# A change to a kernel

A Trainium2 kernel in raw Bass. Each change is traced through the code before it is run; then its result is given, and at the end why.

## The inputs

The reference program's inputs, by name, type and shape:

~~~text
x: float32 [2, 256, 512]
ctx_4096: float32 [2, 512, 512]
L0_attn_Wq: float32 [512, 4096]
L0_attn_bq: float32 [4096]
L0_attn_Wk: float32 [512, 4096]
L0_attn_bk: float32 [4096]
L0_attn_Wv: float32 [512, 4096]
L0_attn_bv: float32 [4096]
L0_attn_Wo: float32 [4096, 512]
L0_attn_bo: float32 [512]
L0_attn_gq: float32 [4096]
L0_attn_gk: float32 [4096]
L0_xattn_x1_scale: float32 [1]
L0_xattn_x1_zp: float32 [1]
L0_xattn_x2_scale: float32 [1]
L0_xattn_x2_zp: float32 [1]
L0_ffn_base_W: float32 [512, 512]
L0_ffn_base_b: float32 [512]
L0_ffn_router_W: float32 [15, 512]
L0_ffn_router_b: float32 [15]
L0_ffn_A: float32 [8, 16, 512]
L0_ffn_B: float32 [8, 512, 16]
L0_ffn_expert_map: int32 [15]
~~~

## The kernel

This version passes the check below. Parts that the changes do not touch are left out, as marked.

~~~python
from contextlib import ExitStack
import concourse.bass as bass
from concourse import mybir
F32 = mybir.dt.float32
F32R = mybir.dt.float32r
BF16 = mybir.dt.bfloat16
I32 = mybir.dt.int32
ALU = mybir.AluOpType
ACT = mybir.ActivationFunctionType
AX = mybir.AxisListType
P = 128
B, S, D = 2, 256, 512
T = B * S
NT = T // P
NC = D // P
SKV = 512
NH, DH = 32, 128
NP = NH // 2
NS = 2 * NH
PW = 2 * DH
INNER = NH * DH
NE, RK, NR = 8, 16, 15
RA = P + NR + 1
EPS_LN, EPS_RMS = 1e-5, 1e-6
ROUND = 12582912.0
MID = 128.0
QMIN, QMAX = 0.0, 255.0
U1 = 2 * NH
def decoder_layer(nc, x, ctx_t, wk, wq, wv, wo, bk, bq, bv, bo, gk, gq, qscal, ra_w, base_b, router_b, bm_w,
                  expert_map, out):
    st = ExitStack()
    with st:
# ... lines 33 to 46 left out
        def here(name, shape, dt, at=None):
            return place(name, shape, dt, at)[0]
        xnt_hi = here("xnt_hi", [P, NC, T], F32R)
        xnt_lo = here("xnt_lo", [P, NC, T], F32R)
        k_all, k_at = place("k_all", [P, NH, T], F32)
        q_all, q_at = place("q_all", [P, NH, T], F32)
        v_hi, vh_at = place("v_hi", [P, 2, NT, PW], F32R)
        v_lo, vl_at = place("v_lo", [P, 2, NT, PW], F32R)
        k_hi, kh_at = place("k_hi", [P, T], F32R)
        k_lo, kl_at = place("k_lo", [P, T], F32R)
# ... lines 57 to 60 left out
        o_hi = here("o_hi", [P, T], F32R)
        o_lo = here("o_lo", [P, T], F32R)
        wo_hi = here("wo_hi", [P, D], F32R)
        wo_lo = here("wo_lo", [P, D], F32R)
        raw, raw_at = place("raw", [P, 4, 512], F32)
# ... lines 66 to 73 left out
        bv_c = here("bv_c", [P, NH], F32)
# ... lines 75 to 91 left out
        acc_k = here("acc_k", [P, T], F32, vh_at + half)
        acc_q = here("acc_q", [P, T], F32, vh_at + half + 2048)
        rkb = here("rkb", [P, T], F32, vl_at + half)
        diag = here("diag", [P, NT, P], F32, vl_at + half + 2048)
        square = here("square", [P, 2, T], F32, pt_at)
        xin = here("xin", [P, NT, D], F32, q_at + (NH - NT) * T * 4)
# ... lines 98 to 111 stand in the diff
        corr = here("corr", [P, B, SKV], F32, q_at + 8 * KS)
        hw = here("hw", [P, NT, P], F32, q_at + 10 * KS)
        ones_b = here("ones_b", [P, P], BF16, q_at + 11 * KS)
        small_at = q_at + 12 * KS
        emf = here("emf", [P, NR], F32, small_at)
        onehot = here("onehot", [P, NE, NR], F32, small_at + 128)
        logit = here("logit", [P, NT, NR], F32, small_at + 1024)
        pr = here("pr", [P, NT, NR], F32, small_at + 1536)
        top8 = here("top8", [P, NT, 8], F32, small_at + 2048)
        cut = here("cut", [P, NT, NR], F32, small_at + 2304)
        kept = here("kept", [P, NT, NR], F32, small_at + 2560)
        spread = here("spread", [P, NT, NE, NR], F32, small_at + 3072)
        gate = here("gate", [P, NT, NE], F32, small_at + 5120)
        fsm = here("fsm", [P, 3 * NT], F32, small_at + 5376)
        cs = here("cs", [P, NT], F32, small_at + 5888)
        cm = here("cm", [P, NT], F32, small_at + 5952)
# ... lines 128 to 137 stand in the diff
        p_v = bank("p_v", [P, 2, PW])
        p_s = bank("p_s", [P, 2, S])
        p_t = bank("p_t", [P, 2, S])
        p_o = bank("p_o", [P, T])
        p_rows = [p_v, p_s, p_t, p_o]
        p_flat = [p_v[:].rearrange("p a b -> p (a b)"), p_s[:].rearrange("p a b -> p (a b)"),
                  p_t[:].rearrange("p a b -> p (a b)"), p_o[:]]
# ... lines 145 to 154 left out
        w_hi_done = sem("w_hi_done")
# ... lines 156 to 169 left out
        scores_ready = sem("scores_ready")
# ... lines 171 to 178 left out
        pv_done = sem("pv_done")
        o_hi_done = sem("o_hi_done")
        o_lo_done = sem("o_lo_done")
# ... lines 182 to 185 left out
        tail_landed = [sem(f"tail_landed{n}") for n in range(8)]
        stored = sem("stored")
        quarter = sem("quarter")
# ... lines 189 to 192 left out
        t_ctxq = sem("t_ctxq")
        t_col = sem("t_col")
        t_corr = sem("t_corr")
# ... lines 196 to 208 left out
        t_hi = sem("t_hi")
        t_lo = sem("t_lo")
# ... lines 211 to 216 left out
        t_onehot = sem("t_onehot")
# ... lines 218 to 233 left out
        def _(sp):
            for t in range(NT):
                sp.dma_start(xin[:, t, :], x[t]).then_inc(x_landed[t], 16)
            for r in range(4):
                sp.dma_start(raw[:, r, :], wk[r]).then_inc(w_landed[r], 16)
            for dst, src in ((bk_c, bk), (bq_c, bq), (bv_c, bv), (g_c, gk), (gq_c, gq)):
                sp.dma_start(dst[:], src).then_inc(const_landed, 16)
            def load_heads(w, i, before):
                for r in range(4):
                    sp.wait_ge(w_lo_dve, before + 4 * i + r - 3)
                    sp.dma_start(raw[:, r, :], w[bass.ds(4 * i + r, 1)].rearrange("a p n -> (a p) n")
                                 ).then_inc(w_landed[r], 16)
            with sp.Fori(1, NH // 4) as i:
                load_heads(wk, i, 0)
            with sp.Fori(0, NH // 4) as i:
                load_heads(wq, i, NH)
            def load_wv(pair, c, n):
                sp.dma_start(raw[:, n, :], wv[bass.ds(2 * pair + c, 1)].rearrange("a p n -> (a p) n")
                             ).then_inc(w_landed[n], 16)
            def load_wo(h):
                sp.dma_start(raw[:, 1, :], wo[bass.ds(h, 1)].rearrange("a p n -> (a p) n")
                             ).then_inc(w_landed[1], 16)
            for n in range(4):
                sp.wait_ge(w_lo_dve, U1 - 3 + n if n < 2 else U1 + n - 1)
                load_wv(n // 2, n % 2, n % 2)
            def pair_loads(p):
                for j in range(4):
                    if isinstance(p, int) and p == 0 and j < 2:
                        sp.wait_ge(w_lo_dve, U1 + 3 + j)
                    else:
                        sp.wait_ge(w_lo_pool, 4 * p + j - 1)
                    if j % 2:
                        load_wo(2 * p + j // 2)
# ... lines 267 to 298 stand in the diff
                pe.wait_ge(t_corr, 1)
            for c in range(NC):
                mm = pe.matmul(p_flat[0], ones_b[:], ctx_q[:, b * NC + c, :], start=(c == 0), stop=(c == NC - 1))
            mm.then_inc(t_col, 1)
        def start_product(pe, t):
            if t >= 2:
                pe.wait_ge(t_tmp, t - 1)
            pe.matmul(p_flat[t % 2], ident[:], corr[:, t // 2, :], start=True, stop=False)
        def transpose_q1(pe, t):
# ... lines 308 to 310 left out
            for c in range(NC):
                mm = pe.transpose(p_flat[2 + t % 2].bitcast(BF16)[:, c * P:(c + 1) * P],
                                  q1[:, t, c * P:(c + 1) * P], ident_b[:])
            mm.then_inc(t_q1t, 1)
        def quant_product(pe, t):
            pe.wait_ge(t_q1t_out, t + 1)
            for c in range(NC):
                pe.matmul(p_flat[t % 2], q1t[:, t, c, :], ctx_q[:, t // 2 * NC + c, :], start=False,
                          stop=(c == NC - 1))
            for c in range(NC):
                mm = pe.matmul(p_flat[2 + t % 2][:, 511:512], q1t[:, t, c, :], ones_b[:, 0:1],
                               start=(c == 0), stop=(c == NC - 1))
            mm.then_inc(t_qq, 1)
        def transpose_x3(pe, t):
            pe.wait_ge(t_xn, t + 1)
            for c in range(NC):
                mm = pe.transpose(acc[t][:, c * P:(c + 1) * P], xn[:, t, c * P:(c + 1) * P], ident[:])
            mm.then_inc(t_x3t, 1)
        def low_rank(pe, t):
            pe.wait_ge(t_x3lo, t + 1)
            if t == 0:
                pe.wait_ge(t_lo, 1)
            hi = ra_hi[:].rearrange("p (c n) -> p c n", c=NC)
            lo = ra_lo[:].rearrange("p (c n) -> p c n", c=NC)
            tt = slice(t * P, (t + 1) * P)
            dst = acc[t][:, 0:RA]
            for c in range(NC):
                pe.matmul(dst, xnt_hi[:, c, tt], hi[:, c, :], start=(c == 0), stop=False)
                pe.matmul(dst, xnt_hi[:, c, tt], lo[:, c, :], start=False, stop=False)
                mm = pe.matmul(dst, xnt_lo[:, c, tt], hi[:, c, :], start=False, stop=(c == NC - 1))
            mm.then_inc(t_ra, 1)
        def base_out(pe, t):
            tt = slice(t * P, (t + 1) * P)
            if t == 0:
                pe.wait_ge(w_lo_pool, NS)
                pe.wait_ge(t_tmp, NT)
            for g in range(2):
                hi, lo = pair_parts(g)
                dst = p_flat[t][:, g * PW:(g + 1) * PW]
                for c in range(NC):
                    pe.matmul(dst, xnt_hi[:, c, tt], hi[:, c, :], start=(g == 0 and c == 0), stop=False,
                              skip_group_check=True)
# ... lines 353 to 355 left out
        def _(pe):
            pe.wait_ge(consts_made, 1)
            for t in range(NT):
                pe.wait_ge(ln_done, t + 1)
                for c in range(NC):
                    mm = pe.transpose(acc[t][:, c * P:(c + 1) * P], xin[:, t, c * P:(c + 1) * P], ident[:])
                mm.then_inc(xt_ready, 1)
            def project(i, r, before):
# ... lines 364 to 369 left out
                for c in range(NC):
                    pe.matmul(acc[n][:], hi[:, c, :], xnt_hi[:, c, :], start=(c == 0), stop=False)
                    pe.matmul(acc[n][:], lo[:, c, :], xnt_hi[:, c, :], start=False, stop=False)
                    mm = pe.matmul(acc[n][:], hi[:, c, :], xnt_lo[:, c, :], start=False, stop=(c == NC - 1))
                mm.then_inc(proj_ready, 1)
            def sum_squares(sums, dst, n):
                pe.wait_ge(summed, n)
                for t in range(NT):
                    mm = pe.matmul(dst[:, t:t + 1], sums[:, t * P:(t + 1) * P], ones[:, 0:1],
                                   start=True, stop=True)
                mm.then_inc(ssq_ready, 1)
# ... lines 381 to 397 left out
            def scores(h, b):
# ... lines 399 to 404 left out
                for a in range(2):
# ... lines 406 to 408 left out
                    mm = pe.matmul(p_s[:, a, :], q_hi[:, qa], k_lo[:, kb], start=False, stop=True)
                mm.then_inc(scores_ready, 1)
            def transpose_probs(s, b):
                pe.wait_ge(p_normed, s + 1)
                for m in range(2):
                    for a in range(2):
                        mm = pe.transpose(p_t[:, m, a * P:(a + 1) * P],
                                          probs[:, b, a, m * P:(m + 1) * P], ident[:])
                mm.then_inc(pt_ready, 1)
            def v_tile(pair, t, par, by, split):
                if t == 0:
                    pe.wait_ge(by, split)
                e = 2 * pair + t // 2
                if t % 2 == 0 and not (isinstance(e, int) and e == 0):
                    pe.wait_ge(v_lo_done, e)
                hi, lo = pair_parts(par)
                tt = slice(t * P, (t + 1) * P)
                for c in range(NC):
                    pe.matmul(p_v[:, t % 2, :], xnt_hi[:, c, tt], hi[:, c, :], start=(c == 0), stop=False)
                    pe.matmul(p_v[:, t % 2, :], xnt_hi[:, c, tt], lo[:, c, :], start=False, stop=False)
                    mm = pe.matmul(p_v[:, t % 2, :], xnt_lo[:, c, tt], hi[:, c, :], start=False,
                                   stop=(c == NC - 1))
# ... lines 431 to 456 stand in the diff
                mm.then_inc(pv_done, 1)
            def pair(p, par, first=False, last=False):
                for j in range(4):
                    b = j % 2
                    h = 2 * p + j // 2
                    s = 2 * h + b
                    if not (last and j == 3):
                        scores(h + b, 1 - b)
                    transpose_probs(s, b)
                    if not last:
                        if first:
# ... lines 468 to 484 stand in the diff
            sum_squares(acc_q, p_flat[2], U1)
            v_tile(0, 2, 0, w_lo_dve, U1 + 2)
# ... lines 487 to 500 stand in the diff
            transpose_q1(pe, 1)
            quant_product(pe, 0)
            quant_product(pe, 1)
            transpose_q1(pe, 2)
            start_product(pe, 2)
            transpose_q1(pe, 3)
            start_product(pe, 3)
            quant_product(pe, 2)
            quant_product(pe, 3)
# ... lines 510 to 521 stand in the diff
            pe.wait_ge(t_hw, 1)
            for t in range(NT):
                mm = pe.transpose(acc[0][:, t * P:(t + 1) * P], hw[:, t, :], ident[:])
            mm.then_inc(t_hwt, 1)
            pe.wait_ge(t_lo, 2)
            pe.wait_ge(t_hwlo, 1)
            for t in range(NT):
                y = p_flat[t]
                pe.matmul(y, hwt_hi[:, t, :], bm_hi[:], start=False, stop=False, skip_group_check=True)
                pe.matmul(y, hwt_lo[:, t, :], bm_hi[:], start=False, stop=False, skip_group_check=True)
                pe.matmul(y, hwt_hi[:, t, :], bm_lo[:], start=False, stop=True, skip_group_check=True
                          ).then_inc(t_y, 1)
        @block.scalar
        def _(act):
            for t in range(NT):
                act.wait_ge(xt_ready, t + 1)
                act.copy(xnt_hi[:, :, t * P:(t + 1) * P], acc[t][:].rearrange("p (c n) -> p c n", c=NC)
                         ).then_inc(xt_hi, 1)
            def weights_hi(i, r, before, landed):
                u = before + 4 * i + r
                act.wait_ge(w_landed[r], 16 * (landed + i + 1))
                if not (isinstance(u, int) and u < 2):
                    act.wait_ge(proj_ready, u - 1)
                act.copy(w_hi[:, r % 2, 0:NC * DH], raw[:, r, :]).then_inc(w_hi_done, 1)
# ... lines 546 to 574 left out
            def pair_weights_hi(n, buf, half_, landed):
                act.wait_ge(w_landed[n], 16 * (NH // 2 + landed))
                act.copy(w_hi[:, buf, half_ * 512:(half_ + 1) * 512], raw[:, n, :]).then_inc(w_hi_done, 1)
            def split_k_hi(h):
                act.copy(k_hi[:], head(k_all, h)).then_inc(kq_hi, 1)
            def split_q_hi(h):
                act.copy(q_hi[:], head(q_all, h)).then_inc(kq_hi, 1)
            def v_half_hi(pair, e, par):
                act.wait_ge(v_ready, 2 * pair + e + 1)
                act.copy(v_hi[:, par, 2 * e:2 * e + 2, :], p_v[:]).then_inc(v_hi_done, 1)
            def exps(h, b):
                s = 2 * h + b
                act.wait_ge(nb_done, s + 1)
                for a in range(2):
                    act.activation(probs[:, b, a, :], p_s[:, a, :], ACT.Exp, bias=nbias[:, b, a:a + 1],
                                   scale=rq_t[:, 2 * b + a:2 * b + a + 1], accum_out=rsum[:, b, a:a + 1]
# ... lines 591 to 596 left out
            pair_weights_hi(0, 0, 0, 1)
            pair_weights_hi(1, 0, 1, 1)
            take(NH // 4 - 1, 2, NH, q_all, bq_c)
            take(NH // 4 - 1, 3, NH, q_all, bq_c)
            pair_weights_hi(0, 1, 0, 2)
            v_half_hi(0, 0, 0)
# ... lines 603 to 608 stand in the diff
                    h = 2 * p + j // 2
                    s = 2 * h + b
                    if b == 0 and not (isinstance(h, int) and h == 0):
                        act.wait_ge(pv_done, 2 * h)
                        act.activation(o_hi[:], p_o[:], ACT.Identity, bias=column(bv_c, h - 1)
                                       ).then_inc(o_hi_done, 1)
                    if b == 0 and not (last and j == 2):
# ... lines 616 to 621 stand in the diff
                        exps(h + b, 1 - b)
                    if b == 1 and not last:
# ... lines 624 to 648 stand in the diff
                               ).then_inc(t_lin, 1)
            def q1_out(t):
                act.wait_ge(t_q1t, t + 1)
                act.copy(q1t[:, t, :, :].rearrange("p c n -> p (c n)"), p_flat[2 + t % 2].bitcast(BF16)[:, 0:D]
                         ).then_inc(t_q1t_out, 1)
            def scaled(t):
                act.wait_ge(t_qq, t + 1)
                act.activation(rsd[:, t:t + 1], p_flat[2 + t % 2][:, 511:512], ACT.Copy, scale=qc[:, 5:6]
                               ).then_inc(t_rsd, 1)
                act.wait_ge(t_rsd, t + 1)
                act.activation(xn[:, t, :], p_flat[t % 2], ACT.Identity, scale=qc[:, 2:3], bias=rsd[:, t:t + 1]
                               ).then_inc(t_tmp, 1)
            def normalise(t):
                act.wait_ge(t_coef, 3 + t)
                act.activation(xn[:, t, :], x_res[:, t, :], ACT.Identity, scale=rstd[:, t:t + 1],
                               bias=cb[:, t:t + 1]).then_inc(t_xn, 1)
            def x3_hi(t):
# ... lines 666 to 675 stand in the diff
                q1_out(t)
            for t in (2, 3):
                linear(t)
            for t in (0, 1):
                scaled(t)
            for t in (2, 3):
# ... lines 682 to 695 left out
            act.copy(hwt_hi[:].rearrange("p t n -> p (t n)"), acc[0][:]).then_inc(t_hwhi, 1)
        @block.gpsimd
        def _(pool):
            made = sem("made")
            pool.memset(ident[:], 0.0).then_inc(made, 1)
            pool.memset(mhalf[:], -0.5).then_inc(made, 1)
            pool.memset(ones[:], 1.0).then_inc(made, 1)
            pool.memset(acc_k[:], 0.0).then_inc(made, 1)
            pool.memset(acc_q[:], 0.0).then_inc(made, 1)
            pool.wait_ge(made, 5)
# ... lines 706 to 713 left out
            def add_square(i, r, before, sums):
# ... lines 715 to 718 left out
                pool.tensor_tensor(sums[:], sums[:], square[:, r % 2, :], ALU.add).then_inc(summed, 1)
            for r in range(4):
                add_square(0, r, 0, acc_k)
            with pool.Fori(1, NH // 4) as i:
# ... lines 723 to 728 left out
            with pool.Fori(1, NH // 4) as i:
                for r in range(4):
                    add_square(i, r, NH, acc_q)
            def chunk_lo(dst, hi, slot, n):
                pool.wait_ge(w_hi_done, U1 + n + 1)
                pool.tensor_tensor(dst, raw[:, slot, :], hi, ALU.subtract).then_inc(w_lo_pool, 1)
            def pair_chunk_lo(buf, half_, slot, n):
                cols = slice(half_ * 512, (half_ + 1) * 512)
                chunk_lo(w_lo[:, buf, cols], w_hi[:, buf, cols], slot, n)
            def split_kq_lo(h):
                pool.wait_ge(kq_hi, 2 * h + 1)
                pool.tensor_tensor(k_lo[:], head(k_all, h), k_hi[:], ALU.subtract).then_inc(kq_lo, 1)
                pool.wait_ge(kq_hi, 2 * h + 2)
# ... lines 742 to 747 stand in the diff
                    if j % 2 == 0 and not (last and j == 2):
                        split_kq_lo(h + 1)
                    if j % 2:
# ... lines 751 to 780 stand in the diff
            pool.wait_ge(tail_landed[5], 16)
            for t in range(NT):
                pool.wait_ge(t_xn, t + 1)
                pool.tensor_tensor(x_res[:, t, :], x_res[:, t, :], bb_b[:], ALU.add).then_inc(t_xbb, 1)
        @block.vector
        def _(dve):
            links = 0
            def link(ins):
                nonlocal links
                links += 1
                ins.then_inc(chain, 1)
                dve.wait_ge(chain, links)
            def variance(src, t, ready):
                link(dve.bn_stats(stats[:, t, :], src))
                link(dve.bn_aggr(mv[:, t, :], stats[:, t, :]))
                dve.tensor_scalar(vare[:, t:t + 1], mv[:, t, 1:2], EPS_LN, None, ALU.add).then_inc(ready, 1)
            for t in range(NT):
                dve.wait_ge(x_landed[t], 16)
                variance(xin[:, t, :], t, ln_var)
                if t >= 1:
                    dve.wait_ge(gpow, t)
                    dve.tensor_scalar(xin[:, t - 1, :], xin[:, t - 1, :], mv[:, t - 1, 0:1], rstd[:, t - 1:t],
                                      ALU.subtract, ALU.mult).then_inc(ln_done, 1)
            dve.wait_ge(gpow, NT)
            dve.tensor_scalar(xin[:, NT - 1, :], xin[:, NT - 1, :], mv[:, NT - 1, 0:1], rstd[:, NT - 1:NT],
                              ALU.subtract, ALU.mult).then_inc(ln_done, 1)
            for t in range(NT):
                dve.wait_ge(xt_hi, t + 1)
                tt = slice(t * P, (t + 1) * P)
                dve.tensor_tensor(xnt_lo[:, :, tt], acc[t][:].rearrange("p (c n) -> p c n", c=NC),
                                  xnt_hi[:, :, tt], ALU.subtract).then_inc(xt_lo, 1)
            def weights_lo(i, r, before):
                dve.wait_ge(w_hi_done, before + 4 * i + r + 1)
# ... lines 814 to 816 left out
            def norm_k(i, r):
                h = 4 * i + r
                dve.scalar_tensor_tensor(out=head(k_all, h), in0=head(k_all, h), scalar=column(g_c, h),
                                         in1=rkb[:], op0=ALU.mult, op1=ALU.mult).then_inc(k_normed, 1)
# ... lines 821 to 837 left out
            for t in range(NT):
                dve.tensor_scalar(diag[:, t, :], ident[:], rk_t[:, t:t + 1], None, ALU.mult).then_inc(diag_made, 1)
# ... lines 840 to 848 left out
            def slot_max(h, b):
                s = 2 * h + b
                dve.wait_ge(scores_ready, s + 1)
# ... lines 852 to 863 left out
            def v_half_lo(pair, e, par):
                dve.wait_ge(v_hi_done, 2 * pair + e + 1)
                dve.tensor_tensor(v_lo[:, par, 2 * e:2 * e + 2, :], p_v[:], v_hi[:, par, 2 * e:2 * e + 2, :],
                                  ALU.subtract).then_inc(v_lo_done, 1)
            def out_lo(h):
                dve.wait_ge(o_hi_done, h + 1)
                dve.scalar_tensor_tensor(out=o_lo[:], in0=p_o[:], scalar=column(bv_c, h), in1=o_hi[:],
                                         op0=ALU.add, op1=ALU.subtract).then_inc(o_lo_done, 1)
            def first_pairs_lo(n):
                dve.wait_ge(w_hi_done, U1 + n + 1)
                cols = slice(n % 2 * 512, n % 2 * 512 + 512)
                dve.tensor_tensor(w_lo[:, n // 2, cols], raw[:, n % 2, :], w_hi[:, n // 2, cols], ALU.subtract
                                  ).then_inc(w_lo_dve, 1)
            dve.wait_ge(kq_hi, 2)
            dve.tensor_tensor(k_lo[:], k_all[:, 0, :], k_hi[:], ALU.subtract).then_inc(kq_lo, 1)
            dve.tensor_tensor(q_lo[:], q_all[:, 0, :], q_hi[:], ALU.subtract).then_inc(kq_lo, 1)
            first_pairs_lo(0)
            first_pairs_lo(1)
            first_pairs_lo(2)
            v_half_lo(0, 0, 0)
            mean_squares(p_flat[2], 2)
            first_pairs_lo(3)
            dve.wait_ge(rms_pow, 2)
# ... lines 887 to 893 stand in the diff
                    s = 2 * h + b
                    end = last and j == 3
                    if not end:
# ... lines 897 to 928 stand in the diff
            dve.reciprocal(qc[:, 0:1], qs_b[:, 0:1])
            dve.reciprocal(qc[:, 1:2], qs_b[:, 2:3])
            dve.tensor_tensor(qc[:, 2:3], qs_b[:, 0:1], qs_b[:, 2:3], ALU.mult)
            dve.tensor_scalar(qc[:, 3:4], qs_b[:, 1:2], -1.0, MID, ALU.mult, ALU.add)
            link(dve.tensor_scalar(qc[:, 4:5], qs_b[:, 3:4], -1.0, MID, ALU.mult, ALU.add))
            dve.tensor_tensor(qc[:, 5:6], qc[:, 4:5], qc[:, 2:3], ALU.mult)
# ... lines 935 to 942 stand in the diff
                ins.then_inc(chain, 1)
# ... lines 944 to 957 stand in the diff
            def pair_coefficients(g):
                a = slice(2 * g, 2 * g + 2)
                dve.wait_ge(t_pow, g + 1)
                link(dve.tensor_scalar(cs[:, a], rstd[:, a], qc[:, 0:1], None, ALU.mult))
                link(dve.tensor_tensor(cm[:, a], mv[:, a, 0], cs[:, a], ALU.mult))
                dve.tensor_scalar(cb[:, a], cm[:, a], -1.0, qs_b[:, 1:2], ALU.mult, ALU.add).then_inc(t_coef, 1)
            def quantise(t0):
                n = [0, 0]
                for k in range(2):
                    t = t0 + k
                    dve.wait_ge(t_lin, t + 1)
                    n[k] = later(dve.tensor_scalar(xn[:, t, :], xn[:, t, :], QMIN, QMAX, ALU.max, ALU.min))
                    if k == 1:
                        done(n[0])
                        dve.tensor_scalar(q1[:, t0, :], xn[:, t0, :], ROUND, ROUND + MID, ALU.add, ALU.subtract
                                          ).then_inc(t_q1, 1)
                done(n[1])
                dve.tensor_scalar(q1[:, t0 + 1, :], xn[:, t0 + 1, :], ROUND, ROUND + MID, ALU.add, ALU.subtract
                                  ).then_inc(t_q1, 1)
            def second_sum(t):
                dve.wait_ge(t_tmp, t + 1)
                dve.tensor_tensor(x_res[:, t, :], acc[t][:], xn[:, t, :], ALU.add).then_inc(t_x2, 1)
            def stats3(t):
                dve.wait_ge(t_x2, t + 1)
                return later(dve.bn_stats(stats[:, t, :], x_res[:, t, :]))
            def variance3(t, n):
                done(n)
                link(dve.bn_aggr(mv[:, t, :], stats[:, t, :]))
                dve.tensor_scalar(vare[:, t:t + 1], mv[:, t, 1:2], EPS_LN, None, ALU.add).then_inc(t_var, 1)
            def bias3(t):
                dve.wait_ge(t_pow, 3 + t)
                dve.scalar_tensor_tensor(out=cb[:, t:t + 1], in0=mv[:, t, 0:1], scalar=-1.0,
                                         in1=rstd[:, t:t + 1], op0=ALU.mult, op1=ALU.mult).then_inc(t_coef, 1)
            def x3_lo(t):
                dve.wait_ge(t_x3hi, t + 1)
# ... lines 993 to 1000 stand in the diff
            quantise(2)
            second_sum(0)
            n = stats3(0)
            second_sum(1)
            variance3(0, n)
# ... lines 1006 to 1021 left out
            dve.wait_ge(tail_landed[6], 16)
# ... lines 1023 to 1029 left out
            dve.tensor_tensor(logit[:], logit[:], wide(fsm[:, 0:NT]), ALU.subtract).then_inc(t_sub, 1)
# ... lines 1031 to 1043 left out
            dve.wait_ge(t_onehot, 1)
# ... lines 1045 to 1049 left out
            for t in range(NT):
                ins = dve.scalar_tensor_tensor(out=hw[:, t, :].rearrange("p (e r) -> p e r", e=NE),
# ... lines 1052 to 1054 left out
            ins.then_inc(t_hw, 1)
            dve.wait_ge(t_hwhi, 1)
            dve.tensor_tensor(hwt_lo[:].rearrange("p t n -> p (t n)"), acc[0][:],
                              hwt_hi[:].rearrange("p t n -> p (t n)"), ALU.subtract).then_inc(t_hwlo, 1)
            for t in range(NT):
                dve.wait_ge(t_xbb, t + 1)
                dve.wait_ge(t_y, t + 1)
                dve.tensor_tensor(xn[:, t, :], p_flat[t], x_res[:, t, :], ALU.add).then_inc(t_out, 1)
# ... lines 1063 to 1106 left out
~~~

## The check

Each version is built for the chip and then run in the instruction-level simulator with its race detector on. The run must end, and the outputs must be finite and agree with the reference within bounds. A version can fail by a data race, a semaphore race, a deadlock, NaN or inf, wrong values, a read of memory that it has not written, or a refusal by the build. The simulator fills memory that was never written with NaN and refuses most reads of bytes that still belong to an earlier tile. The race detector takes semaphore waits and drains, with what follows from them, as order. Queue order serves between TensorE's matmuls and transposes, except in the row-tile case below; on another engine it does not order a compute instruction's write after an earlier compute instruction's read, whatever the distance. It also counts as data races, when nothing orders them, two engines on one PSUM bank and 32-partition quadrant, reads included; two matmuls from different row tiles of one tiling mode into one bank and quadrant; and two Pool instructions in which different Q7 cores both read or both write the same 16 partitions, the cores being counted from each operand's start partition. A wait on an engine's compute instruction covers its earlier compute instructions. Most reads of SBUF or PSUM bytes last written under another tensor's name are refused, padding included.

## Change 1, to the kernel above

~~~diff
--- before.py
+++ after.py
@@ -98,14 +98,14 @@
         KS = T * 4
         x_res = here("x_res", [P, NT, D], F32, k_at)
         ctx_f = here("ctx_f", [P, B * NC, SKV], F32, k_at + 4 * KS)
-        ctx_q = here("ctx_q", [P, B * NC, SKV], BF16, k_at + 12 * KS)
+        rb_b = here("rb_b", [P, NR], F32, k_at + 12 * KS)
+        em_i = here("em_i", [P, NR], I32, k_at + 12 * KS + 64)
+        qs_b = here("qs_b", [P, 4], F32, k_at + 12 * KS + 128)
+        bo_b = here("bo_b", [P, D], F32, k_at + 13 * KS)
+        bb_b = here("bb_b", [P, D], F32, k_at + 14 * KS)
+        bm_f = here("bm_f", [P, D], F32, k_at + 15 * KS)
         ra_f = here("ra_f", [P, NC * RA], F32, k_at + 16 * KS)
-        bm_f = here("bm_f", [P, D], F32, k_at + 18 * KS)
-        bo_b = here("bo_b", [P, D], F32, k_at + 19 * KS)
-        bb_b = here("bb_b", [P, D], F32, k_at + 20 * KS)
-        rb_b = here("rb_b", [P, NR], F32, k_at + 21 * KS)
-        em_i = here("em_i", [P, NR], I32, k_at + 21 * KS + 64)
-        qs_b = here("qs_b", [P, 4], F32, k_at + 21 * KS + 128)
+        ctx_q = here("ctx_q", [P, B * NC, SKV], BF16, k_at + 18 * KS)
         xn = here("xn", [P, NT, D], F32, q_at)
         q1 = here("q1", [P, NT, D], BF16, q_at + 4 * KS)
         q1t = here("q1t", [P, NT, NC, P], BF16, q_at + 6 * KS)
@@ -128,10 +128,14 @@
         cb = here("cb", [P, NT], F32, small_at + 6016)
         rsd = here("rsd", [P, NT], F32, small_at + 5632)
         qc = here("qc", [P, 8], F32, small_at + 5760)
-        ra_hi = here("ra_hi", [P, NC * RA], F32R, vh_at)
-        ra_lo = here("ra_lo", [P, NC * RA], F32R, vl_at)
-        bm_hi = here("bm_hi", [P, D], F32R, kh_at)
-        bm_lo = here("bm_lo", [P, D], F32R, kl_at)
+        ra_hi = here("ra_hi", [P, NC * RA], F32R, q_at + 16 * KS)
+        ra_lo = here("ra_lo", [P, NC * RA], F32R, q_at + 18 * KS)
+        bm_hi = here("bm_hi", [P, D], F32R, q_at + 20 * KS)
+        bm_lo = here("bm_lo", [P, D], F32R, q_at + 21 * KS)
+        wo_last_hi = here("wo_last_hi", [P, D], F32R, q_at + 22 * KS)
+        wo_last_lo = here("wo_last_lo", [P, D], F32R, q_at + 23 * KS)
+        o_last_hi = here("o_last_hi", [P, T], F32R, q_at + 24 * KS)
+        o_last_lo = here("o_last_lo", [P, T], F32R, q_at + 25 * KS)
         hwt_hi = here("hwt_hi", [P, NT, P], F32R, qh_at)
         hwt_lo = here("hwt_lo", [P, NT, P], F32R, ql_at)
         acc = [bank(f"acc{t}", [P, D]) for t in range(NT)]
@@ -267,32 +271,32 @@
                     else:
                         load_wv(p + 2, j // 2, 0)
             pair_loads(0)
-            with sp.Fori(1, 11) as p:
+            with sp.Fori(1, 9) as p:
                 pair_loads(p)
-            sp.wait_ge(scores_ready, 2 * 22)
+            sp.wait_ge(scores_ready, 2 * 18)
             sp.dma_start(qs_b[:], qscal.partition_broadcast(P)).then_inc(tail_landed[0], 16)
             half_ctx = B * NC // 2
             sp.dma_start(ctx_f[:, 0:half_ctx, :], ctx_t[:, 0:half_ctx, :]).then_inc(tail_landed[1], 16)
+            pair_loads(9)
+            sp.dma_start(ctx_f[:, half_ctx:, :], ctx_t[:, half_ctx:, :]).then_inc(tail_landed[1], 16)
+            pair_loads(10)
+            sp.dma_start(bo_b[:], bo.partition_broadcast(P)).then_inc(tail_landed[3], 16)
+            for t in range(NT):
+                sp.dma_start(x_res[:, t, :], x[t]).then_inc(tail_landed[3], 16)
             pair_loads(11)
-            sp.dma_start(ctx_f[:, half_ctx:, :], ctx_t[:, half_ctx:, :]).then_inc(tail_landed[1], 16)
-            pair_loads(12)
             sp.dma_start(ra_f[:], ra_w).then_inc(tail_landed[2], 16)
-            sp.dma_start(bo_b[:], bo.partition_broadcast(P)).then_inc(tail_landed[3], 16)
-            for t in range(NT):
-                sp.dma_start(x_res[:, t, :], x[t]).then_inc(tail_landed[3], 16)
-            pair_loads(13)
             sp.dma_start(bm_f[:], bm_w).then_inc(tail_landed[4], 16)
             sp.dma_start(bb_b[:], base_b.partition_broadcast(P)).then_inc(tail_landed[5], 16)
             sp.dma_start(rb_b[:], router_b.partition_broadcast(P)).then_inc(tail_landed[6], 16)
             sp.dma_start(em_i[:], expert_map.partition_broadcast(P)).then_inc(tail_landed[7], 16)
-            pair_loads(14)
-            pair_loads(15)
+            for p in range(12, NP):
+                pair_loads(p)
             for t in range(NT):
                 sp.wait_ge(t_out, t + 1)
                 sp.dma_start(out[t], xn[:, t, :]).then_inc(stored, 16)
             sp.wait_ge(stored, 16 * NT)
         def column_sums(pe, b):
-            pe.wait_ge(t_ctxq, 2 * (b + 1))
+            pe.wait_ge(t_ctxq, NC * (b + 1))
             if b == 0:
                 pe.wait_ge(t_ones, 1)
             else:
@@ -431,26 +435,30 @@
                 if t % 2:
                     mm.then_inc(v_ready, 1)
             def project_out(h, b, first, last):
-                if b == 0:
-                    pe.wait_ge(o_lo_done, h + 1)
+                if b == 0 or last:
+                    pe.wait_ge(o_lo_done, h + 1 + b)
                     pe.wait_ge(w_lo_pool, 2 * h + 2)
+                oh, ol, wh, wl = (o_last_hi, o_last_lo, wo_last_hi, wo_last_lo) if last else (
+                    o_hi, o_lo, wo_hi, wo_lo)
                 for t in (2 * b, 2 * b + 1):
                     tt = slice(t * P, (t + 1) * P)
-                    pe.matmul(acc[t][:], o_hi[:, tt], wo_hi[:], start=first, stop=False, skip_group_check=True)
-                    pe.matmul(acc[t][:], o_lo[:, tt], wo_hi[:], start=False, stop=False, skip_group_check=True)
-                    mm = pe.matmul(acc[t][:], o_hi[:, tt], wo_lo[:], start=False, stop=last,
+                    pe.matmul(acc[t][:], oh[:, tt], wh[:], start=first, stop=False, skip_group_check=True)
+                    pe.matmul(acc[t][:], ol[:, tt], wh[:], start=False, stop=False, skip_group_check=True)
+                    mm = pe.matmul(acc[t][:], oh[:, tt], wl[:], start=False, stop=last,
                                    skip_group_check=True)
                     if last:
                         mm.then_inc(t_acc, 1)
                 if b == 1 and not last:
                     mm.then_inc(wo_used, 1)
-            def probs_v(h, hin, b, par):
+            def probs_v(h, hin, b, par, own_bank=False):
                 s = 2 * h + b
                 pe.wait_ge(pt_lo_done, s + 1)
                 for m in range(2):
                     cols = slice(hin * DH, (hin + 1) * DH)
                     vh, vl = v_hi[:, par, 2 * b + m, cols], v_lo[:, par, 2 * b + m, cols]
                     dst = p_o[:, b * S:(b + 1) * S]
+                    if own_bank:
+                        dst = p_flat[0][:, b * S:(b + 1) * S]
                     pe.matmul(dst, vh, pt_hi[:, m, :], start=(m == 0), stop=False)
                     pe.matmul(dst, vl, pt_hi[:, m, :], start=False, stop=False)
                     mm = pe.matmul(dst, vh, pt_lo[:, m, :], start=False, stop=(m == 1))
@@ -468,17 +476,22 @@
                             v_tile(p + 1, j, 1 - par, w_lo_dve, U1 + 4)
                         else:
                             v_tile(p + 1, j, 1 - par, w_lo_pool, 4 * p - 1)
-                    if not (first and j < 2):
+                    if not (first and j < 2) and not (last and j == 3):
                         project_out(h - 1, b, first=(first and j >= 2), last=False)
+                    if last and j == 2:
+                        project_out(h - 1, 1, first=False, last=False)
                     if last:
                         pe.wait_ge(xb_done, j + 1)
                         pe.matmul(acc[j][:], ident[:], x_res[:, j, :], start=False, stop=False,
                                   skip_group_check=True)
-                        if j == 3:
-                            column_sums(pe, 0)
                     if j == 0:
                         pe.wait_ge(v_lo_done, 2 * p + 2)
-                    probs_v(h, j // 2, b, par)
+                    if last and j % 2 == 0:
+                        column_sums(pe, j // 2)
+                    if last and j == 3:
+                        project_out(NH - 1, 0, False, True)
+                        pe.wait_ge(t_corr, 2)
+                    probs_v(h, j // 2, b, par, own_bank=(last and j == 3))
             v_tile(0, 0, 0, w_lo_dve, U1 + 2)
             v_tile(0, 1, 0, w_lo_dve, U1 + 2)
             scores(0, 0)
@@ -487,14 +500,13 @@
             v_tile(0, 3, 0, w_lo_dve, U1 + 2)
             pe.wait_ge(ssq_out, 2)
             pair(0, 0, first=True)
-            with pe.Fori(0, (NP - 2) // 2) as i:
+            with pe.Fori(0, (NP - 4) // 2) as i:
                 pair(2 * i + 1, 1)
                 pair(2 * i + 2, 0)
+            pair(NP - 3, 1)
+            pair(NP - 2, 0)
             pair(NP - 1, 1, last=True)
-            column_sums(pe, 1)
-            project_out(NH - 1, 0, False, True)
             project_out(NH - 1, 1, False, True)
-            pe.wait_ge(t_corr, 2)
             start_product(pe, 0)
             start_product(pe, 1)
             transpose_q1(pe, 0)
@@ -510,12 +522,12 @@
             transpose_x3(pe, 0)
             transpose_x3(pe, 1)
             low_rank(pe, 0)
+            transpose_x3(pe, 2)
             base_out(pe, 0)
-            transpose_x3(pe, 2)
+            transpose_x3(pe, 3)
             low_rank(pe, 1)
+            low_rank(pe, 2)
             base_out(pe, 1)
-            transpose_x3(pe, 3)
-            low_rank(pe, 2)
             low_rank(pe, 3)
             base_out(pe, 2)
             base_out(pe, 3)
@@ -603,6 +615,15 @@
             pair_weights_hi(1, 1, 1, 2)
             v_half_hi(0, 1, 0)
             exps(0, 0)
+            def column_part(b):
+                act.wait_ge(t_col, b + 1)
+                act.activation(corr[:, b, :], p_flat[0], ACT.Identity, scale=qc[:, 3:4], bias=qc[:, 6:7]
+                               ).then_inc(t_corr, 1)
+            def last_out_hi(b):
+                act.wait_ge(pv_done, NS - 1 + b)
+                cols = slice(b * S, (b + 1) * S)
+                act.activation(o_last_hi[:, cols], (p_o[:] if b == 0 else p_flat[0])[:, cols], ACT.Identity,
+                               bias=bv_c[:, NH - 1:NH]).then_inc(o_hi_done, 1)
             def pair(p, par, last=False):
                 for j in range(4):
                     b = j % 2
@@ -616,6 +637,8 @@
                         act.wait_ge(scores_ready, 2 * h + 2)
                         split_k_hi(h + 1)
                         split_q_hi(h + 1)
+                    if last and j == 3:
+                        last_out_hi(0)
                     act.wait_ge(pt_ready, s + 1)
                     act.copy(pt_hi[:], p_t[:]).then_inc(pt_hi_done, 1)
                     if not (last and j == 3):
@@ -624,25 +647,28 @@
                         v_half_hi(p + 1, j // 2, 1 - par)
                     if b == 1:
                         act.wait_ge(w_landed[1], 16 * (NH // 2 + 3 + 2 * p + j // 2))
-                        if not (isinstance(h, int) and h == 0):
+                        at_end = last and j == 3
+                        if not (isinstance(h, int) and h == 0) and not at_end:
                             act.wait_ge(wo_used, h)
-                        act.copy(wo_hi[:], raw[:, 1, :]).then_inc(w_hi_done, 1)
+                        act.copy(wo_last_hi[:] if at_end else wo_hi[:], raw[:, 1, :]).then_inc(w_hi_done, 1)
                     else:
                         pair_weights_hi(0, par, j // 2, 3 + 2 * p + j // 2)
-                    if last and j == 1:
+                    if last and j in (1, 2):
+                        column_part(j - 1)
+                    if isinstance(p, int) and p == NP - 2 and j == 1:
                         act.wait_ge(tail_landed[2], 16)
                         act.copy(ra_hi[:], ra_f[:]).then_inc(t_hi, 1)
+                    if isinstance(p, int) and p == NP - 2 and j == 3:
+                        act.wait_ge(tail_landed[4], 16)
+                        act.copy(bm_hi[:], bm_f[:]).then_inc(t_hi, 1)
             pair(0, 0)
-            with act.Fori(0, (NP - 2) // 2) as i:
+            with act.Fori(0, (NP - 4) // 2) as i:
                 pair(2 * i + 1, 1)
                 pair(2 * i + 2, 0)
+            pair(NP - 3, 1)
+            pair(NP - 2, 0)
             pair(NP - 1, 1, last=True)
-            act.wait_ge(pv_done, NS)
-            act.activation(o_hi[:], p_o[:], ACT.Identity, bias=bv_c[:, NH - 1:NH]).then_inc(o_hi_done, 1)
-            def column_part(b):
-                act.wait_ge(t_col, b + 1)
-                act.activation(corr[:, b, :], p_flat[0], ACT.Identity, scale=qc[:, 3:4], bias=qc[:, 6:7]
-                               ).then_inc(t_corr, 1)
+            last_out_hi(1)
             def linear(t):
                 act.wait_ge(t_coef, t // 2 + 1)
                 act.activation(xn[:, t, :], acc[t][:], ACT.Identity, scale=cs[:, t:t + 1], bias=cb[:, t:t + 1]
@@ -666,10 +692,6 @@
                 act.wait_ge(t_x3t, t + 1)
                 act.copy(xnt_hi[:, :, t * P:(t + 1) * P], acc[t][:].rearrange("p (c n) -> p c n", c=NC)
                          ).then_inc(t_x3hi, 1)
-            column_part(0)
-            column_part(1)
-            act.wait_ge(tail_landed[4], 16)
-            act.copy(bm_hi[:], bm_f[:]).then_inc(t_hi, 1)
             for t in (0, 1):
                 linear(t)
             for t in (0, 1):
@@ -742,6 +764,21 @@
                 pool.tensor_tensor(q_lo[:], head(q_all, h), q_hi[:], ALU.subtract).then_inc(kq_lo, 1)
             pool.wait_ge(ssq_out, 2)
             pool.tensor_tensor(rq_t[:], ssq[:], mhalf[:], ALU.pow).then_inc(rms_pow, 1)
+            def prepare_ffn(j):
+                if j == 0:
+                    pool.wait_ge(tail_landed[7], 16)
+                    pool.tensor_copy(emf[:], em_i[:]).then_inc(made, 1)
+                elif j == 1:
+                    pool.wait_ge(made, 6)
+                    for e in range(NE):
+                        ins = pool.tensor_scalar(onehot[:, e, :], emf[:], float(e), None, ALU.is_equal)
+                    ins.then_inc(t_onehot, 1)
+                elif j == 2:
+                    pool.wait_ge(t_hi, 1)
+                    pool.tensor_tensor(ra_lo[:], ra_f[:], ra_hi[:], ALU.subtract).then_inc(t_lo, 1)
+                else:
+                    pool.wait_ge(t_hi, 2)
+                    pool.tensor_tensor(bm_lo[:], bm_f[:], bm_hi[:], ALU.subtract).then_inc(t_lo, 1)
             def pair(p, par, last=False):
                 for j in range(4):
                     h = 2 * p + j // 2
@@ -751,30 +788,24 @@
                         chunk_lo(wo_lo[:], wo_hi[:], 1, 4 + 4 * p + j)
                     else:
                         pair_chunk_lo(par, j // 2, 0, 4 + 4 * p + j)
-                    if last:
+                    if isinstance(p, int) and p == NP - 3:
                         if j == 0:
                             pool.memset(ones_b[:], 1.0).then_inc(t_ones, 1)
                             pool.wait_ge(tail_landed[3], 16 * (NT + 1))
                         pool.tensor_tensor(x_res[:, j, :], x_res[:, j, :], bo_b[:], ALU.add).then_inc(xb_done, 1)
+                    if isinstance(p, int) and p == NP - 2:
+                        prepare_ffn(j)
             pair(0, 0)
-            with pool.Fori(0, (NP - 2) // 2) as i:
+            with pool.Fori(0, (NP - 4) // 2) as i:
                 pair(2 * i + 1, 1)
                 pair(2 * i + 2, 0)
+            pair(NP - 3, 1)
+            pair(NP - 2, 0)
             pair(NP - 1, 1, last=True)
-            pool.wait_ge(t_hi, 1)
-            pool.tensor_tensor(ra_lo[:], ra_f[:], ra_hi[:], ALU.subtract).then_inc(t_lo, 1)
             for g in range(2):
                 pool.wait_ge(t_var, g + 1)
                 pool.tensor_tensor(rstd[:, 2 * g:2 * g + 2], vare[:, 2 * g:2 * g + 2], mhalf[:, 0:2], ALU.pow
                                    ).then_inc(t_pow, 1)
-            pool.wait_ge(t_hi, 2)
-            pool.tensor_tensor(bm_lo[:], bm_f[:], bm_hi[:], ALU.subtract).then_inc(t_lo, 1)
-            pool.wait_ge(tail_landed[7], 16)
-            pool.tensor_copy(emf[:], em_i[:]).then_inc(made, 1)
-            pool.wait_ge(made, 6)
-            for e in range(NE):
-                ins = pool.tensor_scalar(onehot[:, e, :], emf[:], float(e), None, ALU.is_equal)
-            ins.then_inc(t_onehot, 1)
             for t in range(NT):
                 pool.wait_ge(t_var, 3 + t)
                 pool.tensor_tensor(rstd[:, t:t + 1], vare[:, t:t + 1], mhalf[:, 0:1], ALU.pow).then_inc(t_pow, 1)
@@ -887,7 +918,24 @@
             slot_max(0, 0)
             v_half_lo(0, 1, 0)
             slot_norm(0, 0)
-            def pair(p, par, last=False):
+            def last_out_lo(b):
+                dve.wait_ge(o_hi_done, NH + b)
+                cols = slice(b * S, (b + 1) * S)
+                dve.scalar_tensor_tensor(out=o_last_lo[:, cols], in0=(p_o[:] if b == 0 else p_flat[0])[:, cols],
+                                         scalar=bv_c[:, NH - 1:NH], in1=o_last_hi[:, cols], op0=ALU.add,
+                                         op1=ALU.subtract).then_inc(o_lo_done, 1)
+            def quantise_ctx(n, step):
+                c = ctx_f[:, n, :]
+                if step == 0:
+                    dve.tensor_scalar(c, c, qc[:, 1:2], qs_b[:, 3:4], ALU.mult, ALU.add).then_inc(quarter, 1)
+                elif step == 1:
+                    dve.wait_ge(quarter, 2 * n + 1)
+                    dve.tensor_scalar(c, c, QMIN, QMAX, ALU.max, ALU.min).then_inc(quarter, 1)
+                else:
+                    dve.wait_ge(quarter, 2 * n + 2)
+                    dve.tensor_scalar(ctx_q[:, n, :], c, ROUND, ROUND + MID, ALU.add, ALU.subtract
+                                      ).then_inc(t_ctxq, 1)
+            def pair(p, par, last=False, ctx_from=None):
                 for j in range(4):
                     b = j % 2
                     h = 2 * p + j // 2
@@ -897,32 +945,22 @@
                         slot_max(h + b, 1 - b)
                     if b == 0 and not (isinstance(h, int) and h == 0):
                         out_lo(h - 1)
-                    if last:
-                        quantise_ctx(j, 0)
+                    if end:
+                        last_out_lo(0)
+                    if ctx_from is not None:
+                        quantise_ctx(ctx_from + j, 0)
                     dve.wait_ge(pt_hi_done, s + 1)
                     dve.tensor_tensor(pt_lo[:], p_t[:], pt_hi[:], ALU.subtract).then_inc(pt_lo_done, 1)
-                    if last:
-                        quantise_ctx(j, 1)
+                    if ctx_from is not None:
+                        quantise_ctx(ctx_from + j, 1)
                     if not end:
                         slot_norm(h + b, 1 - b)
                     if b == 1 and not last:
                         v_half_lo(p + 1, j // 2, 1 - par)
-                    if last:
-                        quantise_ctx(j, 2)
-            def quantise_ctx(j, step):
-                a = slice(2 * j, 2 * j + 2)
-                c = ctx_f[:, a, :]
-                if step == 0:
-                    dve.tensor_scalar(c, c, qc[:, 1:2], qs_b[:, 3:4], ALU.mult, ALU.add).then_inc(quarter, 1)
-                elif step == 1:
-                    dve.wait_ge(quarter, 2 * j + 1)
-                    dve.tensor_scalar(c, c, QMIN, QMAX, ALU.max, ALU.min).then_inc(quarter, 1)
-                else:
-                    dve.wait_ge(quarter, 2 * j + 2)
-                    dve.tensor_scalar(ctx_q[:, a, :], c, ROUND, ROUND + MID, ALU.add, ALU.subtract
-                                      ).then_inc(t_ctxq, 1)
+                    if ctx_from is not None:
+                        quantise_ctx(ctx_from + j, 2)
             pair(0, 0)
-            with dve.Fori(0, (NP - 2) // 2) as i:
+            with dve.Fori(0, (NP - 4) // 2) as i:
                 pair(2 * i + 1, 1)
                 pair(2 * i + 2, 0)
             dve.wait_ge(tail_landed[0], 16)
@@ -935,8 +973,9 @@
             link(dve.scalar_tensor_tensor(out=qc[:, 6:7], in0=qc[:, 4:5], scalar=float(D), in1=qc[:, 3:4],
                                           op0=ALU.mult, op1=ALU.mult))
             dve.wait_ge(tail_landed[1], 32)
+            pair(NP - 3, 1, ctx_from=0)
+            pair(NP - 2, 0, ctx_from=4)
             pair(NP - 1, 1, last=True)
-            out_lo(NH - 1)
             def later(ins):
                 nonlocal links
                 links += 1
@@ -944,14 +983,15 @@
                 return links
             def done(n):
                 dve.wait_ge(chain, n)
-            def pair_variance(g):
-                t0 = 2 * g
-                for t in (t0, t0 + 1):
+            def pair_stats(g):
+                for t in (2 * g, 2 * g + 1):
                     dve.wait_ge(t_acc, t + 1)
                     n = later(dve.bn_stats(stats[:, t, :], acc[t][:]))
-                done(n - 1)
+                return n
+            def pair_variance(g, n):
+                t0 = 2 * g
+                done(n)
                 later(dve.bn_aggr(mv[:, t0, :], stats[:, t0, :]))
-                done(n)
                 done(later(dve.bn_aggr(mv[:, t0 + 1, :], stats[:, t0 + 1, :])))
                 dve.tensor_scalar(vare[:, t0:t0 + 2], mv[:, t0:t0 + 2, 1], EPS_LN, None, ALU.add
                                   ).then_inc(t_var, 1)
@@ -993,8 +1033,11 @@
                 tt = slice(t * P, (t + 1) * P)
                 dve.tensor_tensor(xnt_lo[:, :, tt], acc[t][:].rearrange("p (c n) -> p c n", c=NC),
                                   xnt_hi[:, :, tt], ALU.subtract).then_inc(t_x3lo, 1)
-            pair_variance(0)
-            pair_variance(1)
+            n = pair_stats(0)
+            last_out_lo(1)
+            pair_variance(0, n)
+            n = pair_stats(1)
+            pair_variance(1, n)
             pair_coefficients(0)
             quantise(0)
             pair_coefficients(1)
~~~

### Trace

1. The hunks, in order.
- Layout: in k_all's space `ctx_q` moves to head 18, and `rb_b`, `em_i`, `qs_b`, `bo_b`, `bb_b`, `bm_f` to heads 12 to 15.
- Layout: in q_all's space `ra_hi`, `ra_lo`, `bm_hi`, `bm_lo` take heads 16 to 21. New names `wo_last_hi`, `wo_last_lo`, `o_last_hi`, `o_last_lo` take heads 22 to 25.
- SP: the loop ends at pair 8, the tail loads start after `scores_ready` 36, and `column_sums` waits for `NC * (b + 1)`.
- PE: the last `project_out` reads the four new tensors; `probs_v` gains `own_bank`; the second of the column sums and the first half of the last projection move into the last pair; pairs 13 and 14 are peeled; the low-rank order changes.
- ACT: `column_part`, `last_out_hi`, a choice between `wo_last_hi` and `wo_hi`, and the `ra_hi` and `bm_hi` copies in pair 14.
- Pool: `prepare_ffn` in pair 14, and the `x_res` addition in pair 13.
- DVE: `last_out_lo`, context quantisation by single slices in pairs 13 and 14, and split statistics.

2. Layout. KS is 2048 bytes, one head. `ctx_q` holds 8*512*2 = 8192 bytes, heads 18 to 21. `ra_f` holds 576*4 = 2304 bytes, heads 16 and 17. `ra_hi` and `ra_lo` each fit two heads. `small_at` begins at head 12 and its last tensor ends at 6032 of the 6144 bytes before head 15. No two live tail tensors overlap.

3. Are the k heads dead when SP writes them? `sp.wait_ge(scores_ready, 2 * 18)` passes when scores for head 17, b = 1, are done, which is in pair 8 at j = 2. Those matmuls needed the splits of heads up to 17, so heads 0 to 17 are no longer read. `ctx_f` (4 to 11), `qs_b` (12), `x_res` (0 to 3) and `ra_f` (16, 17) are covered. `ctx_q` at 18 to 21 is first written by DVE in pair 13, behind scores of head 26. This closes.

4. Can SP stall? `pair_loads(8)` ends on `w_lo_pool` 34, reached in pair 8 at j = 1. It has loaded wo for heads 16 and 17 before the wait at 36, so the consumers can go on. The loads of `ctx_f`, `x_res` and `em_i` precede `pair_loads(12)`, and their waits (`tail_landed[1]` 32, `tail_landed[3]` 80, `tail_landed[7]` 16) come in pairs 13 and 14. Each awaited value is the full total of its DMAs, as the Trainium skill's DMA page requires. No stall.

5. Trip counts. `(NP - 4) // 2` is 6, so the loops run pairs 1 to 12, then 13, 14 and 15 on all four engines. DVE gives 4 `t_ctxq` in pair 13 and 4 in pair 14. PE waits for 4 and 8. The counts agree.

6. Does the use of `p_v` by the last pair collide? At j = 0 PE waits `v_lo_done` 32 before `column_sums(0)`. ACT reads it in `column_part(0)` at j = 1, and `column_sums(1)` has a `t_corr` wait in its b != 0 branch. At j = 3 PE does `pe.wait_ge(t_corr, 2)` before `probs_v(..., own_bank=True)` writes columns 256 to 511. ACT then reads after `pv_done` 64, DVE after `o_hi_done` 33, and `start_product(pe, 0)` follows `o_lo_done` 33. The bank is ordered throughout.

7. Do the o halves deadlock? `o_hi_done` is 31 after head 30. `last_out_hi(0)` waits `pv_done` 63, given at j = 2, and makes 32. DVE's `last_out_lo(0)` waits 32 and makes `o_lo_done` 32, which `project_out(31, 0)` awaits as h + 1 + b = 32. The second half gives 33 on each. DVE's `last_out_lo(1)` sits after `pair_stats(0)`, which needs `t_acc` 1 and 2 from `project_out(31, 0)`; that precedes it on PE. No cycle. `o_last_hi` and `o_last_lo` are both written under their names before being read.

8. Who writes the last wo tensors? ACT at the last j = 3 runs `act.copy(wo_last_hi[:] if at_end else wo_hi[:], raw[:, 1, :])`, so `wo_last_hi` has a writer. For the low part, the only producer on Pool is the context line `chunk_lo(wo_lo[:], wo_hi[:], 1, 4 + 4 * p + j)`. It stands directly under `if j % 2:` (old line 750), and the hunk offsets leave just three unchanged lines between the two Pool hunks. It has no branch for `last`. At p = 15, j = 3 it waits `w_hi_done` 64 + 67 + 1 = 132 and writes `wo_lo` from raw minus `wo_hi`, where `wo_hi` still holds head 30.

9. Does any other line write `wo_last_lo`? The name is new, so lines left out unchanged cannot use it. In the diff it occurs in its declaration and in PE's choice `(o_last_hi, o_last_lo, wo_last_hi, wo_last_lo) if last`. DVE's added functions write `o_last_lo`, `ctx_q`, `ctx_f` and `stats`. There is no writer.

10. What does PE then do? `project_out(NH - 1, 0, False, True)` waits `w_lo_pool` 64, which Pool's misdirected instruction still supplies, so nothing hangs. The third matmul, `pe.matmul(acc[t][:], oh[:, tt], wl[:], ...)`, reads `wo_last_lo` at q head 23. Those bytes were last written as `q_all` head 23 and have not been touched under the new name. The check refuses such a read.

11. Does a race come first, on `wo_lo`? Pool overwrites it at the last j = 3 while PE may read it for head 30. ACT's wo copy there follows its wait for `pv_done` 63, which comes after `project_out(30, 1)` on PE, and the Trainium skill states that matmuls complete in program order. Pool's write follows ACT's copy through `w_hi_done` 132. It is ordered, so no race.

12. Remaining places. `ra_hi` and `bm_hi` are copied in pair 14 after `tail_landed[2]` and `tail_landed[4]`, and Pool subtracts after `t_hi` 1 and 2; q heads 16 to 21 died in pair 10 at the latest. Pool's `onehot` waits `made` 6. PE reads `x_res` after `xb_done`, finished in pair 13. `low_rank(2)` waits `t_x3lo` 3 after `transpose_x3(pe, 2)`. These close.

13. Forecast: the missing producer of `wo_last_lo` is met on every schedule, at the first half of the last head's projection, before any output. The read finds bytes that still belong to `q_all` and should be refused. Were it let through, the sums would be wrong, but the refusal comes first.

Verdict before the run: it reads memory that it has not written, or goes out of bounds (chance of passing: 3 in 100).

### Result

The version read memory that it had not written, or went out of bounds.

~~~text
RuntimeError: Attempt to read data for sbuf tensor wo_last_lo_132 (id: 89) accessed memory that's potentially conflicting with
  - q_all_52 (line 46, 
~~~

## Trying a fix

Steps 8 to 10 found it: `wo_last_lo_132` (id 89) has no writer, so PE's read meets bytes of `q_all_52`; the message is cut after "line 46,". Pool's `chunk_lo` must produce `wo_last_lo` from `wo_last_hi` at the last j = 3, matching ACT's choice.

~~~diff
--- before.py
+++ after.py
@@ -786,5 +786,7 @@
                         split_kq_lo(h + 1)
                     if j % 2:
-                        chunk_lo(wo_lo[:], wo_hi[:], 1, 4 + 4 * p + j)
+                        at_end = last and j == 3
+                        chunk_lo(wo_last_lo[:] if at_end else wo_lo[:], wo_last_hi[:] if at_end else wo_hi[:],
+                                 1, 4 + 4 * p + j)
                     else:
                         pair_chunk_lo(par, j // 2, 0, 4 + 4 * p + j)
~~~

Pool still waits `w_hi_done` 132, behind ACT's copy into `wo_last_hi`, and still raises `w_lo_pool` to 64, which PE awaits; no count changes. Head 23 of `q_all` was split long before, and Pool's wait for `w_hi_done` 132 covers those reads: ACT's as earlier compute of ACT, and Pool's own through `kq_lo`, PE's scores and ACT's waits for `scores_ready`; so the new write is ordered. The remaining risk is a fault hidden behind the refused read, most likely in the reordered low-rank tail, whose DVE side is partly left out. A pass is likely. Chance of passing: 85 in 100.

The patched version passed the check.

The run confirms that the missing producer was the fault and that no second one hid in the reordered tail within this check; the patched version was not run on a chip. The patch cures the fault: `wo_last_lo` now holds the last head's residual. It adds no wait and keeps the change's separate buffers. The printed code shows no other place to mend.

## Why change 1 failed

The deciding rule is the check's: most reads of SBUF or PSUM bytes last written under another tensor's name are refused, and this matmul's read is one of them. A semaphore wait orders instructions, and says nothing of which buffer they filled. Before the change, Pool wrote and PE read the same `wo_lo` for each head, so the count and the buffer agreed. A chip would be harmed too: by the code, old q values would enter the last head's projection as if they were weight residuals (not run).

The trace in hindsight. The forecast was right, and steps 8 to 10, which decided it, hold.

Two slips, on which nothing rests. Step 1 lists the wait of `column_sums` under SP, but it is PE's: `pe.wait_ge(t_ctxq, NC * (b + 1))`. Step 4 places the wait for `tail_landed[1]` 32 in pairs 13 and 14, but DVE makes it just before `pair(NP - 3, 1, ctx_from=0)`.

The lines of step 8 were in print: the kernel shows `if j % 2:`, and the diff shows the `chunk_lo` under it.

To carry over. When a change moves a consumer to a new tensor, find the instruction, on whichever engine, that writes the bytes it reads under the new name; a semaphore count that still adds up does not show that the right buffer was filled.
